# Low-pass token mixing, rotary attention and top-two expert feed-forward layer

A Trainium2 kernel in raw Bass, and a series of changes to it. Each change is traced through the code, then its result is given.

The kernel runs three phases: a front phase over 8 quads of 512 tokens, a routing phase, and an expert phase over gathered tiles of 128 rows. In the front phase the sync engine streams inputs and weights in, the tensor engine multiplies into PSUM, and the scalar, vector and gpsimd engines evacuate, normalise and rotate. Weights are split into a high and a low F32R half, the scalar engine writing the high half and vector or gpsimd subtracting it to leave the low one. The early buffers, `xta` and `xtb` among them, share their bytes with weight buffers that are filled later. Order between engines within a phase comes from explicit semaphores; ring counters are preset by `RING`, so `made(n)` means that item `n` exists and `freed(n)` that item `n - RING` is consumed.

## The inputs

The reference program's inputs, by name, type and shape:

~~~text
x: float32 [16, 16, 16, 192]
L0_conv_W1: float32 [48, 192]
L0_conv_b1: float32 [48]
L0_conv_W2: float32 [192, 48]
L0_conv_b2: float32 [192]
L1_attn_Wq: float32 [192, 192]
L1_attn_bq: float32 [192]
L1_attn_Wk: float32 [192, 16]
L1_attn_bk: float32 [16]
L1_attn_Wv: float32 [192, 16]
L1_attn_bv: float32 [16]
L1_ffn_gate_w: float32 [8, 192]
L1_ffn_gate_bank: float32 [8, 192, 384]
L1_ffn_up_bank: float32 [8, 192, 384]
L1_ffn_down_bank: float32 [8, 384, 192]
~~~

## The kernel

This version passes the check below. Parts that the changes do not touch are left out, as marked.

~~~python
import math
from contextlib import ExitStack
import concourse.bass as bass
from concourse import mybir
F32 = mybir.dt.float32
F32R = mybir.dt.float32r
I32 = mybir.dt.int32
ALU = mybir.AluOpType
ACT = mybir.ActivationFunctionType
AX = mybir.AxisListType
P = 128
IMAGES, SIDE, C = 16, 16, 192
SEQ = SIDE * SIDE
TOKENS = IMAGES * SEQ
DH = 48
DP = 64
CB = C - P
XC = C + 2
HEADS, HD = 12, 16
QW = C + 3 * HD
EXPERTS, HID = 8, 384
TILES = TOKENS // P
QT = 4
QUADS = TILES // QT
HT, HR = 2, 4
LAG = 3
LAG_OUT = LAG + 1
RING = 2
XR = 12
AHEAD = 7
AT_ONCE = 3
YR = XR
SR = PADS = 4
TILES_USED = 2 * TOKENS // P + EXPERTS - 1
TILES_MAX = -(-TILES_USED // XR) * XR
GC = C + CB
ROW = GC + 8
EARLY = (QUADS - 2) * QT
DOWN_AT = {2: (0,), 3: (1, 2), 4: (3, 4), 5: (5, 6), 6: (7,)}
EPS = 1e-5
SCALE = HD ** -0.5
def quad(i, s):
    return RING * i + s
def turned(i, r):
    return i + r // RING, r % RING
def made(n):
    return n + 1 + RING
def freed(n):
    return n + 1
def bcast(ap, axis, n):
    v = ap.unsqueeze(axis)
    shape = list(v.shape)
    shape[axis] = n
    return v.broadcast_to(shape)
def program(nc, x, xT, w1, w2, lowpass, wqkv, cos, sin, gate, wgu, down, tri, ident, iotas, ytab, out):
    rows = nc.dram_tensor("rows", [TOKENS + P, ROW], F32)
    row_tiles = rows[0:TOKENS, :].rearrange("(t p) c -> p t c", p=P)
    with ExitStack() as whole:
        def keep(name, shape, dt=F32):
            return whole.enter_context(nc.sbuf_tensor(name, shape, dt))
        with ExitStack() as over:
            def place(name, shape, dt=F32):
                return over.enter_context(nc.sbuf_tensor(name, shape, dt))
            early = [place("w1a", [P, P]), place("w1b", [CB + 1, P]), place("w2s", [P, C]), place("lp", [P, 2, SEQ]),
                     place("g", [P, RING, 2, 2, DP]), place("g_hi", [P, RING, 2, 2, DP], F32R),
                     place("g_lo", [P, RING, 2, 2, DP], F32R), place("yt", [P, RING, SEQ]),
                     place("yt_hl", [P, RING, 2, SEQ], F32R), place("lp_hi", [P, 2, SEQ], F32R),
                     place("lp_lo", [P, 2, SEQ], F32R), place("w2_hi", [P, C], F32R), place("w2_lo", [P, C], F32R)]
            used = 2 * P + 3 * C + 12 * SEQ + 3 * RING * 4 * DP
            place("room_a", [P, EXPERTS * 6 * C - used + EXPERTS * 2 * HID - TOKENS])
            early.append(place("xta", [P, TOKENS]))
            place("room_b", [P, EXPERTS * 2 * HID - TOKENS])
            early.append(place("xtb", [CB + 1, TOKENS]))
        wd = keep("wd", [P, EXPERTS, 2, 3 * C], F32R)
        wa_hi = keep("wa_hi", [P, EXPERTS, 2 * HID], F32R)
        wb_hi = keep("wb_hi", [P, EXPERTS, 2 * HID], F32R)
        w_lo = keep("w_lo", [P, EXPERTS, 2, 2 * HID], F32R)
        eye = keep("eye", [P, P])
        idx_map = keep("idx_map", [P, TILES_MAX, 2], I32)
        tile_exp = keep("tile_exp", [P, TILES_MAX], I32)
        switch = keep("switch", [P, TILES_MAX], I32)
        xs = keep("xs", [P, TILES, XC])
        shift, rstd = keep("shift", [P, TILES]), keep("rstd", [P, TILES])
        lg = keep("lg", [P, TILES, EXPERTS])
        wqa, wqb = keep("wqa", [P, QW]), keep("wqb", [CB + 2, QW])
        gate_w = keep("gate_w", [P, 6 * EXPERTS])
        cos_t, sin_t = keep("cos_t", [P, QT, 24]), keep("sin_t", [P, QT, 24])
        tables = [(gate_w[:], gate)] + [(dst[:, 2 * h:2 * h + 2, :], src.rearrange("(h p) d -> p h d", p=P))
                                        for dst, src in ((cos_t, cos), (sin_t, sin)) for h in range(2)]
        scattered = [whole.enter_context(nc.semaphore(f"scattered{s}")) for s in range(SR)]
        with ExitStack() as middle:
            choice = [middle.enter_context(nc.sbuf_tensor(n, [P, TILES, EXPERTS], F32)) for n in ("pr", "m1", "m2", "both", "gates", "desc")]
            front_phase(nc, early, xs, shift, rstd, eye, wa_hi, wb_hi, w_lo, wd, wqa, wqb, cos_t, sin_t, gate_w, lg, choice, rows, row_tiles,
                        x, xT, w1, w2, lowpass, wgu, down, ytab, ident, wqkv, tables, iotas[1], out)
            routing_phase(nc, lg, choice, tri, iotas, row_tiles, idx_map, tile_exp, switch, out, scattered)
        expert_phase(nc, eye, rows, out, wa_hi, wb_hi, w_lo, wd, idx_map, tile_exp, switch, scattered)
class Scope:
    def __init__(self, nc, stack, phase):
        self.nc, self.stack, self.phase = nc, stack, phase
    def sb(self, name, shape, dt=F32):
        return self.stack.enter_context(self.nc.sbuf_tensor(f"{self.phase}_{name}", shape, dt))
    def ps(self, name, shape):
        return self.stack.enter_context(self.nc.psum_tensor(f"{self.phase}_{name}", shape, F32))
    def sem(self, name):
        return self.stack.enter_context(self.nc.semaphore(f"{self.phase}_{name}"))
def front_phase(nc, early, xs, shift, rstd, eye, wa_hi, wb_hi, w_lo, wd, wqa, wqb, cos_t, sin_t, gate_w, lg, choice, rows, row_tiles,
                x, xT, w1, w2, lowpass, wgu, down, ytab, ident, wqkv, tables, desc_table, out):
    pr, desc = choice[0], choice[5]
    wa_lo, wb_lo = w_lo[:, :, 0, :], w_lo[:, :, 1, :]
    last = QUADS - 1
    with ExitStack() as stack:
        a = Scope(nc, stack, "front")
        w1a, w1b, w2s, lp, g, g_hi, g_lo, yt, yt_hl, lp_hi, lp_lo, w2_hi, w2_lo, xta, xtb = (v[:] for v in early)
        y_bias, half = a.sb("y_bias", [P, 1]), a.sb("half", [P, 1])
        sel = a.sb("sel", [P, CB + 1])
        xr = a.sb("xr", [P, RING, QT, C])
        xa, xb = a.sb("xa", [P, RING, QT * P]), a.sb("xb", [CB + 2, RING, QT * P])
        ra = a.sb("ra", [P, 6 * P])
        kv, pv = a.sb("kv", [P, RING, QT, QW - C]), a.sb("pv", [P, QT, C])
        ka, kb, kr = a.sb("ka", [P, QT, 24]), a.sb("kb", [P, QT, 24]), a.sb("kr", [P, QT, 24])
        kc, kd, kk = a.sb("kc", [P, QT, HD]), a.sb("kd", [P, QT, HD]), a.sb("kk", [P, RING, QT, HD])
        prod = a.sb("prod", [P, QT, HEADS, HD])
        score, diff = a.sb("score", [P, RING, QT * HEADS]), a.sb("diff", [P, RING, QT * HEADS])
        ex, den = a.sb("ex", [P, RING, QT * HEADS]), a.sb("den", [P, RING, QT * HEADS])
        rec, wt = a.sb("rec", [P, RING, QT * HEADS]), a.sb("wt", [P, RING, QT * HEADS])
        stats, mv = a.sb("stats", [P, RING, QT, 6]), a.sb("mv", [P, RING, QT, 2])
        vtmp, minus = a.sb("vtmp", [P, RING, QT]), a.sb("minus", [P, RING, QT])
        zero = a.sb("zero", [P, ROW])
        ps_w1, ps_f = a.ps("ps_w1", [P, RING, 512]), a.ps("ps_f", [P, RING, 512])
        ps_c = a.ps("ps_c", [P, RING, 2, 512])
        ps_a, ps_b = ps_w1[:, 0], ps_w1[0:CB + 2, 1]
        ps_ra, ps_rb = ps_f[:, 0], ps_f[:, 1]
        ps_q = ps_c
        wide, bias_row, w2_filled, filled = a.sem("wide"), a.sem("bias_row"), a.sem("w2_filled"), a.sem("filled")
        w1_in, consts_in, wq_in, tables_in, desc_in = (a.sem(n) for n in ("w1_in", "consts_in", "wq_in", "tables_in", "desc_in"))
        xt_in = [a.sem(f"xt_in{q}") for q in range(QUADS)]
        x_in = [a.sem(f"x_in{q}") for q in range(QUADS)]
        w_in = [a.sem(f"w_in{e}") for e in range(EXPERTS)]
        down_in = a.sem("down_in")
# ... lines 140 to 163 left out
        with nc.Block() as block:
            @block.sync
            def _(sp):
                def load_turned(q):
                    at = bass.ts(q, QT * P)
                    sp.dma_start(xta[:, at], xT[0:P, at]).then_inc(xt_in[q], 16)
                    sp.dma_start(xtb[0:CB, at], xT[P:C, at]).then_inc(xt_in[q], 16)
                def load_rows(q):
                    sp.dma_start(xs[:, bass.ts(q, QT), :].rearrange("p t c -> p (t c)"),
                                 x[:, bass.ts(q, QT * XC)]).then_inc(x_in[q], 16)
                def load_weights(e):
                    sp.dma_start(w_lo[:, e].rearrange("p b h -> p (b h)").bitcast(F32), wgu[:, e, :]).then_inc(w_in[e], 16)
                sp.wait_ge(wide, 2)
                sp.dma_start(w1a[:, 0:DH], w1[0:P, :]).then_inc(w1_in, 16)
                sp.dma_start(w1b[:, 0:DH], w1[P:C + 1, :]).then_inc(w1_in, 16)
                load_turned(0)
                load_turned(1)
                sp.dma_start(lp, lowpass.rearrange("(h p) s -> p h s", p=P)).then_inc(consts_in, 16)
                sp.wait_ge(w2_filled, 1)
                sp.dma_start(w2s[0:DH + 1, :], w2).then_inc(consts_in, 16)
                sp.dma_start(w2s[DP:DP + DH + 1, :], w2).then_inc(consts_in, 16)
                sp.dma_start(y_bias[:], ytab).then_inc(consts_in, 16)
                load_rows(0)
                load_turned(2)
                sp.dma_start(wqa[:], wqkv[0:P, :]).then_inc(wq_in, 16)
                sp.dma_start(wqb[0:CB, :], wqkv[P:C, :]).then_inc(wq_in, 16)
                sp.dma_start(wqb[CB + 1:CB + 2, :], wqkv[C:C + 1, :]).then_inc(wq_in, 16)
                load_rows(1)
                for q in range(3, QUADS):
                    load_turned(q)
                    load_rows(q - 1)
                    if q > 3:
                        load_weights(q - 4)
                load_rows(last)
                sp.dma_start(eye[:], ident).then_inc(tables_in, 16)
                for dst, src in tables:
                    sp.dma_start(dst, src).then_inc(tables_in, 16)
                for e in range(4, EXPERTS):
                    load_weights(e)
                sp.dma_start(desc[:], desc_table).then_inc(desc_in, 16)
                sp.wait_ge(filled, 3)
                sp.dma_start(rows[TOKENS:TOKENS + P, :], zero[:]).then_inc(stored, 16)
                sp.wait_ge(w2_done, made(last))
                for e in range(EXPERTS):
                    sp.dma_start(wd[:, e, 1, :].bitcast(F32), down[:, e, :]).then_inc(down_in, 16)
                for s in range(RING):
                    sp.sem_inc(rows_out[s], 32)
                for q in range(QUADS):
                    s = q % RING
                    sp.wait_ge(xr_done, made(q))
                    sp.dma_start(row_tiles[:, bass.ts(q, QT), 0:C], xr[:, s]).then_inc(rows_out[s], 16)
                    sp.dma_start(row_tiles[:, bass.ts(q, QT), C:GC], xr[:, s, :, P:C]).then_inc(rows_out[s], 16)
                    sp.wait_ge(res_done, made(q))
                    sp.dma_start(out_tiles[:, bass.ts(q, QT), :], xs[:, bass.ts(q, QT), 0:C]).then_inc(base_out[s], 16)
                sp.wait_ge(stored, 16)
                for s in range(RING):
                    sp.wait_ge(rows_out[s], 32 * (QUADS // RING + 1))
                    sp.wait_ge(base_out[s], 16 * (QUADS // RING))
            @block.tensor
            def _(pe):
                for c in (w1_done, fft_done, w2_done, tr_done, rtr_done, proj_done, lg_mm_done):
                    pe.sem_inc(c, RING)
                def in_product(q):
# ... lines 227 to 229 left out
                    for t in range(QT):
                        at, tile = ps_w1[:, s, t * P:(t + 1) * P], bass.ts(QT * q + t, P)
                        nc.tensor.matmul(at, xta[:, tile], w1a, start=True, stop=False)
                        ins = nc.tensor.matmul(at, xtb[:, tile], w1b, start=False, stop=True)
                    ins.then_inc(w1_done, 1)
                def lowpass_product(q):
# ... lines 236 to 238 left out
                    for h in range(2):
                        hi, lo = (v[:, s, h].rearrange("p m d -> p (m d)") for v in (g_hi, g_lo))
                        nc.tensor.matmul(ps_f[:, s, 0:SEQ], hi, lp_hi[:, h, :], start=(h == 0), stop=False)
                        nc.tensor.matmul(ps_f[:, s, 0:SEQ], hi, lp_lo[:, h, :], start=False, stop=False)
                        ins = nc.tensor.matmul(ps_f[:, s, 0:SEQ], lo, lp_hi[:, h, :], start=False, stop=(h == 1))
                    ins.then_inc(fft_done, 1)
                def out_product(q):
# ... lines 246 to 255 left out
                def column_sums():
                    pe.wait_ge(wq_in, 3 * 16)
                    pe.wait_ge(filled, 2)
                    nc.tensor.matmul(ps_f[0:CB + 1, 1, 0:QW], sel[:], wqa[:], start=True, stop=False)
                    nc.tensor.matmul(ps_f[0:CB + 1, 1, 0:QW], sel[0:CB, :], wqb[0:CB, :], start=False,
                                     stop=True).then_inc(sum_done, 1)
                def turn(q):
# ... lines 263 to 296 left out
                pe.wait_ge(w1_in, 2 * 16)
                pe.wait_ge(bias_row, 1)
                in_product(0)
                in_product(1)
                pe.wait_ge(const_lo_done, 1)
                lowpass_product(0)
                pe.wait_ge(bias_row, 2)
                in_product(2)
                column_sums()
                pe.wait_ge(sum_out, 1)
                lowpass_product(1)
                out_product(0)
                for q in range(3, QUADS):
                    in_product(q)
                    lowpass_product(q - 1)
# ... lines 312 to 321 left out
                pe.wait_ge(added, made(last))
                for n in range(QUADS + LAG_OUT):
                    if n + 1 < QUADS:
                        project(n + 1)
                    if n + 2 < QUADS:
                        turn(n + 2)
                    if n >= LAG_OUT:
                        logits(n - LAG_OUT)
                    if 0 <= n - LAG < QUADS:
                        turn_route(n - LAG)
            @block.scalar
            def _(act):
# ... lines 334 to 345 left out
                def magnitude(q):
# ... lines 347 to 349 left out
                    act.wait_ge(yt_lo_done, freed(q))
                    nc.scalar.activation(yt[:, s, :], ps_f[:, s, 0:SEQ], ACT.Abs, bias=y_bias[:, 0:1])
                    for m in range(2):
                        b = slice(DP * m, DP * (m + 1))
                        ins = nc.scalar.activation(yt_hl[b, s, m, :], ps_f[b, s, 0:SEQ], ACT.Abs, bias=y_bias[b, 0:1])
                    ins.then_inc(abs_done, 1)
                def split(e):
                    act.wait_ge(w_in[e], 16)
                    act.wait_ge(w1_done, made(e))
                    nc.scalar.activation(wa_hi[:, e, :], wa_lo[:, e, :].bitcast(F32), ACT.Copy)
                    nc.scalar.activation(wb_hi[:, e, :], wb_lo[:, e, :].bitcast(F32), ACT.Copy).then_inc(hi_done, 1)
                def split_down(e):
                    nc.scalar.activation(wd[:, e, 0, :], wd[:, e, 1, :].bitcast(F32), ACT.Copy).then_inc(down_hi_done, 1)
                def out_of_psum(q):
# ... lines 364 to 368 left out
                def copy_key_value(q):
                    s = q % RING
                    act.wait_ge(proj_done, made(q))
                    act.wait_ge(pv_done, freed(q))
                    for t in range(QT):
                        ins = nc.scalar.activation(kv[:, s, t, :], ps_q[:, s, t // 2, (t % 2) * QW + C:(t % 2 + 1) * QW],
                                                   ACT.Copy, scale=rstd[:, bass.ds(QT * q + t, 1)])
                    ins.then_inc(kv_done, 1)
                def exponential(q):
                    s = q % RING
                    act.wait_ge(diff_done, made(q))
                    nc.scalar.activation(ex[:, s], diff[:, s], ACT.Exp, scale=SCALE).then_inc(ex_done, 1)
                def copy_logits(q):
                    act.wait_ge(lg_mm_done, made(q))
                    nc.scalar.activation(lg[:, bass.ts(q, QT), :],
                                         ps_rb[:, bass.ds(2 * P, QT * EXPERTS)].rearrange("p (t e) -> p t e", t=QT),
                                         ACT.Copy).then_inc(lg_done, 1)
                def route_out_of_psum(q):
                    act.wait_ge(rtr_done, made(q))
                    nc.scalar.activation(ra[:, 0:4 * P], ps_ra, ACT.Copy)
                    nc.scalar.activation(ra[:, 4 * P:6 * P], ps_rb[:, 0:2 * P], ACT.Copy).then_inc(rev_done, 1)
                def norm_route(q):
                    s = q % RING
                    act.wait_ge(rows_out[s], 32 * (q // RING) + 32)
                    act.wait_ge(rtr_done, freed(q))
                    act.wait_ge(dev_done, made(q))
                    for t in range(QT):
                        at = QT * q + t
                        ins = nc.scalar.activation(xr[:, s, t, :], xs[:, at, 0:C], ACT.Identity, bias=shift[:, bass.ds(at, 1)],
                                                   scale=rstd[:, bass.ds(at, 1)])
                    ins.then_inc(xr_done, 1)
                act.wait_ge(consts_in, 4 * 16)
                act.wait_ge(filled, 1)
                nc.scalar.activation(lp_hi, lp, ACT.Copy)
                nc.scalar.activation(w2_hi, w2s, ACT.Copy).then_inc(const_hi_done, 1)
                gelu(0)
                gelu(1)
                magnitude(0)
                gelu(2)
                act.wait_ge(sum_done, 1)
                nc.scalar.activation(wqb[CB:CB + 1, :], ps_f[CB:CB + 1, 1, 0:QW], ACT.Copy).then_inc(sum_out, 1)
                magnitude(1)
                for q in range(3, QUADS):
                    gelu(q)
                    magnitude(q - 1)
                    if q > 3:
                        split(q - 4)
                magnitude(last)
                out_of_psum(0)
                split(4)
                copy_key_value(0)
                out_of_psum(1)
                for n in range(QUADS + LAG_OUT):
                    if n < QUADS:
                        exponential(n)
                    if n + 1 < QUADS:
                        copy_key_value(n + 1)
                    if n + 2 < QUADS:
                        out_of_psum(n + 2)
                    if n >= LAG_OUT:
                        copy_logits(n - LAG_OUT)
                    if 0 <= n - LAG < QUADS:
                        route_out_of_psum(n - LAG)
                    if n == EARLY // QT + LAG_OUT - 1:
                        act.wait_ge(early_less, 1)
                        nc.scalar.activation(pr[:, 0:EARLY], lg[:, 0:EARLY], ACT.Exp).then_inc(early_ex, 1)
                    if 0 <= n - RING < QUADS:
                        norm_route(n - RING)
                    if n < EXPERTS - 5:
                        split(5 + n)
                    if n == 2:
                        act.wait_ge(down_in, 16 * EXPERTS)
                    for e in DOWN_AT.get(n, ()):
                        split_down(e)
            @block.gpsimd
            def _(pool):
                for c in (in_eps, in_pow, in_dev, pow_done, eps_done, mean_done, dev_done, kk_done, pv_done):
                    pool.sem_inc(c, RING)
                nc.gpsimd.memset(g, 0.0)
                nc.gpsimd.memset(half[:], -0.5).then_inc(filled, 1)
                nc.gpsimd.memset(sel[:, 0:CB], 0.0)
                nc.gpsimd.memset(sel[:, CB:CB + 1], -1.0).then_inc(filled, 1)
                nc.gpsimd.memset(zero[:], 0.0).then_inc(filled, 1)
                pool.wait_ge(filled, 3)
                def in_deviation(q):
                    s, at = q % RING, bass.ts(q, QT)
                    pool.wait_ge(in_mv, made(q))
                    pool.sem_inc(pool_turn, 1)
                    nc.gpsimd.tensor_scalar(vtmp[:, s, :], xs[:, at, C + 1], EPS, None, ALU.add).then_inc(in_eps, 1)
                    pool.wait_ge(in_eps, made(q))
                    pool.sem_inc(pool_turn, 1)
                    nc.gpsimd.tensor_tensor(rstd[:, at], vtmp[:, s, :], half[:, 0:1].broadcast_to([P, QT]),
                                            ALU.pow).then_inc(in_pow, 1)
                    pool.wait_ge(in_pow, made(q))
                    pool.sem_inc(pool_turn, 1)
                    nc.gpsimd.tensor_tensor(xs[:, at, C + 1], vtmp[:, s, :], rstd[:, at], ALU.mult).then_inc(in_dev, 1)
                def split(e):
                    pool.wait_ge(hi_done, e + 1)
                    pool.sem_inc(pool_turn, 1)
                    nc.gpsimd.tensor_tensor(wa_lo[:, e, :], wa_lo[:, e, :].bitcast(F32), wa_hi[:, e, :].bitcast(F32), ALU.subtract)
                def split_down(e):
                    pool.wait_ge(down_hi_done, e + 1)
                    pool.sem_inc(pool_turn, 1)
                    low = wd[:, e, 1, :]
                    nc.gpsimd.tensor_tensor(low, low.bitcast(F32), wd[:, e, 0, :].bitcast(F32), ALU.subtract)
                def rotate_key(q):
                    s = q % RING
                    pool.wait_ge(kv_done, made(q))
                    pool.wait_ge(prod_done, freed(q))
                    pool.sem_inc(pool_turn, 1)
                    nc.gpsimd.tensor_tensor(ka[:], kv[:, s, :, 0:24], cos_t[:], ALU.mult)
                    nc.gpsimd.tensor_tensor(kb[:], kv[:, s, :, 8:32], sin_t[:], ALU.mult).then_inc(rope_step, 1)
                    pool.wait_ge(rope_step, 3 * q + 1)
                    nc.gpsimd.tensor_tensor(kr[:], ka[:], kb[:], ALU.add).then_inc(rope_step, 1)
                    pool.wait_ge(rope_step, 3 * q + 2)
                    nc.gpsimd.tensor_tensor(kc[:], kr[:, :, 0:HD], cos_t[:, :, 0:HD], ALU.mult)
                    nc.gpsimd.tensor_tensor(kd[:], kr[:, :, 8:8 + HD], sin_t[:, :, 0:HD], ALU.mult).then_inc(rope_step, 1)
                    pool.wait_ge(rope_step, 3 * q + 3)
                    nc.gpsimd.tensor_tensor(kk[:, s], kc[:], kd[:], ALU.subtract).then_inc(kk_done, 1)
                def weigh_value(q):
                    s = q % RING
                    pool.wait_ge(wt_done, made(q))
                    pool.wait_ge(res_done, q + RING)
                    pool.sem_inc(pool_turn, 1)
                    w = wt[:, s].rearrange("p (t h) -> p t h", t=QT)
                    for h in range(2):
                        t = slice(2 * h, 2 * h + 2)
                        ins = nc.gpsimd.tensor_tensor(pv[:, t, :].rearrange("p t (h d) -> p t h d", h=HEADS),
                                                      bcast(w[:, t, :], 3, HD),
                                                      bcast(kv[:, s, t, 2 * HD:3 * HD], 2, HEADS), ALU.mult)
                    ins.then_inc(pv_done, 1)
                def deviation(q):
                    s, at = q % RING, bass.ts(q, QT)
                    pool.wait_ge(mv_done, made(q))
                    pool.sem_inc(pool_turn, 1)
                    nc.gpsimd.tensor_scalar(vtmp[:, s, :], mv[:, s, :, 1], EPS, None, ALU.add).then_inc(eps_done, 1)
                    nc.gpsimd.tensor_scalar(minus[:, s, :], mv[:, s, :, 0], -1.0, None, ALU.mult).then_inc(mean_done, 1)
                    pool.wait_ge(eps_done, made(q))
                    pool.sem_inc(pool_turn, 1)
                    nc.gpsimd.tensor_tensor(rstd[:, at], vtmp[:, s, :], half[:, 0:1].broadcast_to([P, QT]),
                                            ALU.pow).then_inc(pow_done, 1)
                    pool.wait_ge(pow_done, made(q))
                    pool.wait_ge(mean_done, made(q))
                    pool.sem_inc(pool_turn, 1)
                    nc.gpsimd.tensor_tensor(shift[:, at], minus[:, s, :], rstd[:, at], ALU.mult).then_inc(dev_done, 1)
                for q in range(QUADS - 1):
                    in_deviation(q)
                    if q > 1:
                        split(q - 2)
                pool.wait_ge(tables_in, 16 * (len(tables) + 1))
                rotate_key(0)
                in_deviation(last)
                for n in range(QUADS):
                    if n + 1 < QUADS:
                        rotate_key(n + 1)
                    weigh_value(n)
# ... lines 525 to 527 left out
                for e in range(5, EXPERTS):
                    split_down(e)
            @block.vector
            def _(dve):
                nc.vector.memset(w1a, 0.0).then_inc(wide, 1)
                nc.vector.memset(w1b, 0.0).then_inc(wide, 1)
                nc.vector.memset(xtb[CB:CB + 1, 0:2 * QT * P], 1.0).then_inc(bias_row, 1)
                nc.vector.memset(w2s, 0.0).then_inc(w2_filled, 1)
                nc.vector.memset(xtb[CB:CB + 1, 2 * QT * P:], 1.0).then_inc(bias_row, 1)
                for c in (g_lo_done, yt_lo_done, added, in_stats, in_mv, prod_done, score_done, diff_done, den_done,
                          rec_done, wt_done, res_done, stats_done, mv_done):
# ... lines 539 to 545 left out
                def yt_low(q):
# ... lines 547 to 549 left out
                    for m in range(2):
                        b, o = slice(DP * m, DP * (m + 1)), slice(DP * (1 - m), DP * (2 - m))
                        ins = nc.vector.tensor_tensor(yt_hl[o, s, m, :], yt[b, s], yt_hl[b, s, m, :].bitcast(F32),
                                                      ALU.subtract)
# ... lines 554 to 573 left out
                def split(e):
                    dve.wait_ge(hi_done, e + 1)
                    nc.vector.tensor_tensor(wb_lo[:, e, :], wb_lo[:, e, :].bitcast(F32), wb_hi[:, e, :].bitcast(F32), ALU.subtract)
                    if e > 4:
                        nc.vector.tensor_tensor(wa_lo[:, e, :], wa_lo[:, e, :].bitcast(F32), wa_hi[:, e, :].bitcast(F32),
                                                ALU.subtract)
                def split_down(e):
                    dve.wait_ge(down_hi_done, e + 1)
                    low = wd[:, e, 1, :]
                    nc.vector.tensor_tensor(low, low.bitcast(F32), wd[:, e, 0, :].bitcast(F32), ALU.subtract)
# ... lines 584 to 628 left out
                yt_low(0)
                for q in range(2, QUADS):
                    g_low(q)
                    yt_low(q - 1)
# ... lines 633 to 636 left out
                split(0)
                for n in range(QUADS):
                    scores(n)
                    if n:
# ... lines 641 to 644 left out
                    if 2 < n:
                        split_down(n - 3)
                residual(last)
                steps = [0]
# ... lines 649 to 663 left out
    def reduce(dst, src, op):
        then(nc.vector.tensor_reduce(dst, src, AX.X, op))
    def over(ap):
        return bcast(ap, 2, EXPERTS)
# ... lines 668 to 695 left out
def routing_phase(nc, lg, choice, tri, iotas, row_tiles, idx_map, tile_exp, switch, out, scattered):
    E, T = EXPERTS, TILES
    pr, m1, m2, both, gates, desc = choice
    with ExitStack() as stack:
# ... lines 700 to 729 left out
        with nc.Block() as block:
            @block.sync
            def _(sp):
                for dst, src in consts:
                    sp.dma_start(dst[:], src).then_inc(consts_in, 16)
                sp.wait_ge(gates_done, 1)
                sp.dma_start(row_tiles[:, :, GC:ROW], gates[:]).then_inc(gates_out, 16)
                sp.wait_ge(gates_out, 16)
            @block.gpsimd
            def _(pool):
                nc.gpsimd.memset(ones[:], 1.0).then_inc(filled, 1)
                nc.gpsimd.memset(zero[:], 0.0).then_inc(filled, 1)
                pool.wait_ge(filled, 2)
                for k in range(PADS):
                    at = TOKENS + k * P
                    nc.gpsimd.dma_start(out[at:at + P, :], zero[:]).then_inc(scattered[k], 16)
                for k in range(PADS):
                    pool.wait_ge(scattered[k], 16)
            @block.scalar
            def _(act):
                act.wait_ge(diff_done, 1)
                nc.scalar.activation(pr[:, EARLY:T], lg[:, EARLY:T], ACT.Exp).then_inc(ex_done, 1)
                act.wait_ge(consts_in, 16 * len(consts))
                def token_at(i, s):
                    q = HR * i + s
                    act.wait_ge(hot_done, q + 1)
                    for k in range(2):
                        for t in range(HT):
                            ins = nc.scalar.activation(hot_a[:, s, k, t, :], hot_j[:, s, k, t, :], ACT.Copy,
                                                       scale=idp[:, k, bass.ds(HT * q + t, 1)])
                    ins.then_inc(hot_a_done, 1)
                with act.Fori(0, TILES // HT // HR) as i:
                    for s in range(HR):
                        token_at(i, s)
            @block.tensor
            def _(pe):
                pe.sem_inc(map_done, HR)
                pe.wait_ge(consts_in, 16 * len(consts))
                pe.wait_ge(chosen, 1)
                pe.wait_ge(filled, 1)
                flat = both[:].rearrange("p t e -> p (t e)")
                nc.tensor.matmul(ps_p[:, 0:T * E], trit[:], flat, start=True, stop=True)
                nc.tensor.matmul(ps_t[:, 0:T * E], ones[:], flat, start=True, stop=True).then_inc(counted, 1)
                for q in range(TILES // HT):
                    s = q % HR
                    pe.wait_ge(hot_a_done, q + 1)
                    for k in range(2):
                        for t in range(HT):
                            ins = nc.tensor.matmul(ps_m[:, 0:TILES_MAX], hot_b[:, s, k, t, :], hot_a[:, s, k, t, :],
                                                   start=(q + k + t == 0), stop=(q + k + t == TILES // HT - 1 + HT))
                    ins.then_inc(map_done, 1)
# ... lines 781 to 788 left out
                def reduce(dst, src, op):
                    then(nc.vector.tensor_reduce(dst, src, AX.X, op))
# ... lines 791 to 839 left out
def expert_phase(nc, eye, rows, out, wa_hi, wb_hi, w_lo, wd, idx_map, tile_exp, switch, scattered):
    with ExitStack() as stack:
# ... lines 842 to 859 left out
        N = TILES_MAX
        REST = TILES_USED - (N - XR)
        with nc.Block() as block:
            @block.gpsimd
            def _(pool):
                def gather(j):
                    slot = j % XR
                    nc.gpsimd.indirect_dma_start(
                        xt[:, slot, :], None, rows.ap(),
                        bass.IndirectOffsetOnAxis(ap=idx_map[:, j, 0:1], axis=0)).then_inc(gathered[slot], 16)
                def scatter(j):
                    pool.wait_ge(y_done, made(j))
                    pool.wait_ge(clear, j + 1)
                    nc.gpsimd.indirect_dma_start(
                        out, bass.IndirectOffsetOnAxis(ap=idx_map[:, j, 1:2], axis=0),
                        y[:, j % YR, :], None, compute_op=ALU.add).then_inc(scattered[j % SR], 16)
                for j in range(AHEAD):
                    if j >= AT_ONCE:
                        pool.wait_ge(xt_done, made(j - AT_ONCE))
                    gather(j)
                for j in range(TILES_USED):
                    scatter(j)
                    if j + AHEAD < TILES_USED:
                        gather(j + AHEAD)
# ... lines 884 to 887 left out
                def expert(i, r):
                    return pe.value_load(tile_exp[0:1, bass.ds(XR * i + r, 1)]) % EXPERTS
# ... lines 890 to 924 left out
                def gate_product(i, r, e):
                    pe.wait_ge(x_lob_done, made(XR * i + r))
                    product(r, e, ps_g, 0, gate_done)
                def up_product(r, e):
                    product(r, e, ps_u, HID, up_done)
# ... lines 930 to 943 left out
                def keep_busy(n):
                    for _ in range(n):
                        nc.tensor.matmul(ps_g[:, 0, 0:HID], wa_hi[:, 0, 0:P], wa_hi[:, 0, 0:HID], start=True, stop=True)
# ... lines 947 to 965 left out
            def _(act):
                for c in (x_hi_done, silu_done, h_hi_done, weighed):
                    act.sem_inc(c, RING)
                def x_high(i, r):
                    j, s = XR * i + r, r % RING
                    act.wait_ge(xt_done, made(j))
                    nc.scalar.activation(x_hi[:, s, :], ps_x[:, 0:2 * P], ACT.Copy).then_inc(x_hi_done, 1)
                def silu(i, r):
                    j, s = XR * i + r, r % RING
                    act.wait_ge(gate_done, made(j))
                    nc.scalar.activation(sg[:, s, :], ps_g[:, s, 0:HID], ACT.Silu).then_inc(silu_done, 1)
                def h_high(i, r):
                    j, s = XR * i + r, r % RING
                    act.wait_ge(ht_done, made(j))
                    nc.scalar.activation(h_hi[:, s, :], ps_h[:, 0:HID], ACT.Copy).then_inc(h_hi_done, 1)
                def weigh(i, r):
                    j, slot, s = XR * i + r, r % XR, r % RING
                    e = act.value_load(tile_exp[0:1, bass.ds(j, 1)]) % EXPERTS
                    act.wait_ge(y_mm, made(j))
                    nc.scalar.activation(yy[:, s].rearrange("p h c -> p (h c)"), ps_y[:, s, 0:2 * C], ACT.Copy,
                                         scale=xt[:, slot, bass.ds(GC + e, 1)]).then_inc(weighed, 1)
                nc.scalar.activation(sg[:, 0, 0:1], eye[:, 0:1], ACT.Silu)
                x_high(0, 0)
                x_high(0, 1)
                silu(0, 0)
                x_high(0, 2)
                h_high(0, 0)
                silu(0, 1)
                for r in range(2, XR + 2):
                    x_high(0, r + 1)
                    h_high(0, r - 1)
                    silu(0, r)
                    weigh(0, r - 2)
                with act.Fori(1, N // XR - 1) as i:
                    for r in range(2, XR + 2):
                        x_high(i, r + 1)
                        h_high(i, r - 1)
                        silu(i, r)
                        weigh(i, r - 2)
                n = N // XR - 1
                for r in range(2, REST + 2):
                    if r + 1 < REST:
                        x_high(n, r + 1)
                    if r - 1 < REST:
                        h_high(n, r - 1)
                    if r < REST:
                        silu(n, r)
                    weigh(n, r - 2)
            @block.vector
            def _(dve):
# ... lines 1016 to 1023 left out
                def x_low(i, r):
                    j, s = XR * i + r, r % RING
                    dve.wait_ge(x_hi_done, made(j))
                    nc.vector.tensor_tensor(x_lo[:, s, :], ps_x[:, 0:P], x_hi[:, s, 0:P].bitcast(F32),
                                            ALU.subtract).then_inc(x_lo_done, 1)
                    b = x_hi[CB:P, s, P:2 * P]
                    nc.vector.tensor_tensor(b, ps_x[CB:P, P:2 * P], b.bitcast(F32), ALU.subtract).then_inc(x_lob_done, 1)
                def hidden(i, r):
                    j, s = XR * i + r, r % RING
# ... lines 1033 to 1073 left out
            def _(sp):
                def landed(j):
                    sp.wait_ge(scattered[j % SR], 16 * (j // SR) + 32)
                def landed_if_switched(j):
                    moved = sp.value_load(may_meet[0:1, j + 1:j + 2], min_val=0, max_val=16)
                    sp.wait_ge(scattered[j % SR], moved + 16 * (j // SR) + 16)
                sp.dma_start(top[:], idx_map[P - 1:P, :, :]).then_inc(top_in, 16)
                sp.sem_inc(clear, 1)
                sp.wait_ge(meet_done, 1)
                for j in range(1, TILES_USED):
                    if j > 1:
                        landed(j - 2)
                    landed_if_switched(j - 1)
                    sp.sem_inc(clear, 1)
                for j in range(TILES_USED - SR, TILES_USED):
                    landed(j)
def kernel(**inputs):
# ... lines 1091 to 1094 left out
    f = np.float32
    get = {k: np.asarray(v) for k, v in inputs.items()}
    x = get["x"].reshape(TOKENS, C)
    line = int((SIDE * SIDE * 0.25) ** 0.5 // 2)
    mask = np.zeros((SIDE, SIDE))
    mask[SIDE // 2 - line:SIDE // 2 + line, SIDE // 2 - line:SIDE // 2 + line] = 1.0
    unit = np.eye(SEQ).reshape(SEQ, SIDE, SIDE)
    spec = np.fft.fftshift(np.fft.fft2(unit, norm="forward"), axes=(-2, -1)) * mask
    low = np.fft.ifft2(np.fft.ifftshift(spec, axes=(-2, -1)), norm="forward").real.reshape(SEQ, SEQ)
    inv = (1.0 / 10000.0 ** (np.arange(0, HD, 2, dtype=f) / f(HD))).astype(f)
    ang = np.arange(SEQ, dtype=f)[:, None] * inv[None, :]
    cos, sin = np.cos(ang).astype(f), np.sin(ang).astype(f)
    rep = lambda v: np.ascontiguousarray(np.broadcast_to(v.astype(f).reshape(1, -1), (P, v.size)))
    p = np.arange(P)
    token = (p[:, None] + P * np.arange(TILES)[None, :] + 1).astype(f)
    iotas = [
        rep(np.arange(P)),
        rep(np.tile(EXPERTS - np.arange(EXPERTS), TILES)),
        rep(np.tile((np.arange(TILES) > 0), EXPERTS)),
# ... lines 1114 to 1117 left out
    ytab = np.zeros((P, 1), f)
    ytab[[DH, DP + DH]] = 1.0
    rows = lambda *v: np.ascontiguousarray(np.concatenate(v, 0))
    wk, bk = get["L1_attn_Wk"], get["L1_attn_bk"]
    wqkv = rows(np.concatenate([get["L1_attn_Wq"], wk, wk, get["L1_attn_Wv"]], 1),
                np.concatenate([get["L1_attn_bq"], bk, bk, get["L1_attn_bv"]])[None, :])
    gate_w = get["L1_ffn_gate_w"].T
    none, blank = np.zeros((CB, EXPERTS), f), np.zeros((P, EXPERTS), f)
    wgu = np.concatenate([get["L1_ffn_gate_bank"], get["L1_ffn_up_bank"]], 2).transpose(1, 0, 2)
    arrays = {
        "x": np.pad(x.reshape(TILES, P, C).transpose(1, 0, 2), ((0, 0), (0, 0), (0, XC - C))).reshape(P, TILES * XC),
        "xT": np.ascontiguousarray(x.T),
        "w1": rows(get["L0_conv_W1"].T, get["L0_conv_b1"][None, :]),
        "w2": rows(get["L0_conv_W2"].T, get["L0_conv_b2"][None, :]),
        "lowpass": low.astype(f),
        "wqkv": wqkv,
        "cos": np.concatenate([cos, cos, cos], 1),
        "sin": np.concatenate([-sin, sin, -sin], 1),
        "gate": np.concatenate([gate_w[0:P], blank,
                                rows(gate_w[P:C], none), rows(none, gate_w[0:CB]),
                                blank, gate_w[CB:C]], 1),
        "wgu": np.ascontiguousarray(np.concatenate([wgu[0:P], rows(wgu[P:C], wgu[P:C])], 2)),
        "down": np.ascontiguousarray(get["L1_ffn_down_bank"].reshape(EXPERTS, 3, P, C).transpose(2, 0, 1, 3)).reshape(P, EXPERTS, 3 * C),
        "tri": np.triu(np.ones((P, P), f), 1),
        "ident": np.eye(P, dtype=f),
# ... lines 1143 to 1146 left out
    ap = {k: nc.dram_tensor(f"in_{k}", v.shape, mb.dt.from_np(v.dtype), kind="ExternalInput").ap()
          for k, v in arrays.items()}
    out = nc.dram_tensor("out_0", (TOKENS + PADS * P, C), mb.dt.float32, kind="ExternalOutput").ap()
    tables = [ap.pop(f"iota{k}") for k in range(len(iotas))]
    program(nc, **ap, iotas=tables, out=out)
    r = run(nc, [{f"in_{k}": v for k, v in arrays.items()}], core_ids=[0])
    return r.results[0]["out_0"][0:TOKENS].reshape(get["x"].shape)
~~~

## The check

Each version is built for the chip and then run in the instruction-level simulator with its race detector on. The run must end, and the outputs must be finite and agree with the reference within bounds. A version can fail by a data race (a PSUM bank conflict among them), a semaphore race, a deadlock, NaN or inf, wrong values, a read of memory that it has not written, or a refusal by the build. The simulator fills memory that was never written with NaN and refuses most reads of bytes that still belong to an earlier tile.

## Change 1, to the kernel above

~~~diff
--- before.py
+++ after.py
@@ -36,7 +36,6 @@
 GC = C + CB
 ROW = GC + 8
 EARLY = (QUADS - 2) * QT
-DOWN_AT = {2: (0,), 3: (1, 2), 4: (3, 4), 5: (5, 6), 6: (7,)}
 EPS = 1e-5
 SCALE = HD ** -0.5
 def quad(i, s):
@@ -436,10 +435,10 @@
                         norm_route(n - RING)
                     if n < EXPERTS - 5:
                         split(5 + n)
-                    if n == 2:
+                    elif n < QUADS:
                         act.wait_ge(down_in, 16 * EXPERTS)
-                    for e in DOWN_AT.get(n, ()):
-                        split_down(e)
+                        for e in ((0, 1), (2, 3), (4, 5), (6,), (7,))[n - (EXPERTS - 5)]:
+                            split_down(e)
             @block.gpsimd
             def _(pool):
                 for c in (in_eps, in_pow, in_dev, pow_done, eps_done, mean_done, dev_done, kk_done, pv_done):
~~~

The change removes `DOWN_AT` and issues the scalar engine's `split_down` calls from an inline tuple at `n` from 3 to 7, with the `down_in` wait in that branch. Two things are to be checked: whether the tuple yields every expert once, in the order that `down_hi_done` counts, and whether the scalar engine reaches each `split_down(e)` without needing work queued behind the `vector` or `gpsimd` wait for it.

`EXPERTS - 5` is 3 and `QUADS` is 8, so `elif n < QUADS:` is taken for `n` from 3 to 7 and the tuple index runs from 0 to 4. It yields 0 and 1, 2 and 3, 4 and 5, 6, 7: eight ascending calls, one `down_hi_done` increment each, on one in-order engine. A count of `e + 1` therefore means that expert `e` is written. `act.wait_ge(down_in, 16 * EXPERTS)` asks for 128, which the sync engine's eight loads supply without awaiting any `split_down`.

Vector calls `split_down(n - 3)`, so it wants expert `e`, from 0 to 4, at step `e + 3`. The scalar engine issues it at step `3 + e // 2`, never a higher number. In that step it awaits `diff_done` for its own quad and `pv_done` and `dev_done` for lower ones, and vector has `scores` of that quad in front of `split_down(e)`. Gpsimd's `split_down` calls for 5 to 7 end its block, so no `pv_done` or `dev_done` increment lies behind them. No circle closes.

Verdict: it passes the check.

Result: the version passed the check.

## Change 2, on top of change 1

~~~diff
--- before.py
+++ after.py
@@ -65,7 +65,7 @@
                      place("g_lo", [P, RING, 2, 2, DP], F32R), place("yt", [P, RING, SEQ]),
                      place("yt_hl", [P, RING, 2, SEQ], F32R), place("lp_hi", [P, 2, SEQ], F32R),
                      place("lp_lo", [P, 2, SEQ], F32R), place("w2_hi", [P, C], F32R), place("w2_lo", [P, C], F32R)]
-            used = 2 * P + 3 * C + 12 * SEQ + 3 * RING * 4 * DP
+            used = 2 * P + 3 * C + 10 * SEQ + 3 * RING * 4 * DP
             place("room_a", [P, EXPERTS * 6 * C - used + EXPERTS * 2 * HID - TOKENS])
             early.append(place("xta", [P, TOKENS]))
             place("room_b", [P, EXPERTS * 2 * HID - TOKENS])
~~~

The change lowers the `SEQ` coefficient in `used` from 12 to 10, which lengthens `room_a` and moves `xta` and `xtb` up by `2 * SEQ` elements per partition. Two things are to be checked: whether `load_weights(0)` writes no bytes of `w_lo` that `xtb` still needs for `in_product(last)`, and whether `split(0)` writes no bytes of `wb_hi` that hold unread columns of `xta`.

The `over` stack closes before the `keep` buffers are placed, so both start at the same byte. `wd`, `wa_hi` and `wb_hi` take 9216, 6144 and 6144 elements per partition, which puts `w_lo` at 21504. With `room_a` 6336 elements long, `xtb` spans 17920 to 22016, and its columns 3584 to 4095, those of the last quad, lie in `w_lo[:, 0]`.

`load_weights(0)` writes 1536 elements from 21504 at `q` of 4. Sync has awaited only `wide` and `w2_filled`, which cover vector's first four memsets. The fifth, `nc.vector.memset(xtb[CB:CB + 1, 2 * QT * P:], 1.0)`, raises `bias_row`, which sync never awaits. Two unordered writes meet on the same bytes: a data race. Even a finished row of ones would be overwritten before `in_product(last)` reads it.

`xta` now ends at 15872 and `wb_hi` begins at 15360. `split(0)` awaits `w1_done` at `made(0)`, and `gelu(4)` in front of it at `made(4)`, which proves nothing past `in_product(4)`, so it can overwrite unread columns. This second fault comes later, since `split(0)` first awaits `w_in[0]` from the racing load.

Verdict: it fails with a data race.

Result: the version failed with a data race.

~~~text
RaceCondition: Single-core race (core 0)
WRITE(w_lo) without proper synchronization with prior op WRITE(xtb) which is DVE instruction #5, but this WRITE is only synchronized with DVE instructions through #4. The current op is SDMA packets on HWDGE queue of SP (qSPDynamicHW) engines 0,1,2,3,4,5,6,7,8,9,10,11,12,13,14,15 (#23 on engine 0).
Prior Instruction I-1397 : DVE Memset out=[dt.float32@xtb_set+263168:[[4096, 1], [1, 3072]]] mode=Const constant=1065353216  update:S[front_bias_row]++1
Current Instruction I-77 :  SP DMACopy out=[dt.float32@w_lo_set:[[12288, 128], [1, 1536]]] in=[dt.float32@in_wgu_set:[[12288, 128], [1, 1536]]] queue=qSPDynamicHW mode=Copy oob_is_err=True cce_op=AluOpType.bypass single_packet=False ant_dge_precooked=True  update:S[front_w_in0]+=16
~~~

## Change 3, to the kernel above

~~~diff
--- before.py
+++ after.py
@@ -66,7 +66,7 @@
                      place("g_lo", [P, RING, 2, 2, DP], F32R), place("yt", [P, RING, SEQ]),
                      place("yt_hl", [P, RING, 2, SEQ], F32R), place("lp_hi", [P, 2, SEQ], F32R),
                      place("lp_lo", [P, 2, SEQ], F32R), place("w2_hi", [P, C], F32R), place("w2_lo", [P, C], F32R)]
-            used = 2 * P + 3 * C + 12 * SEQ + 3 * RING * 4 * DP
+            used = 2 * P + 3 * C + 10 * SEQ + 3 * RING * 4 * DP
             place("room_a", [P, EXPERTS * 6 * C - used + EXPERTS * 2 * HID - TOKENS])
             early.append(place("xta", [P, TOKENS]))
             place("room_b", [P, EXPERTS * 2 * HID - TOKENS])
~~~

The change counts `10 * SEQ` instead of `12 * SEQ` in `used`, so `room_a` grows and `xta`, `room_b` and `xtb` start `2 * SEQ` elements later in each partition. Two things are to be checked: whether `xta` stays clear of each `wb_hi` slice until `in_product` has read its columns, and whether `xtb` ends where `w_lo` begins, so that `load_turned` and `load_weights` write disjoint bytes.

`room_a` becomes 6336 elements, so `xta` spans 11776 to 15872 per partition, while `wb_hi` begins at 9216 + 6144 = 15360. Columns 3584 to 4095 of `xta` thus lie in `wb_hi[:, 0, :]`. The scalar engine's `split(0)` awaits `w1_done` at `made(0)`, that is 3, of which `pe.sem_inc(c, RING)` presets 2. That wait alone proves one product, and the wait of `gelu(4)` in front of it proves those up to `in_product(4)`; the last quad's columns may still be unread. This is a fault, but `split(0)` stands behind `act.wait_ge(w_in[e], 16)`, so a load comes first.

That load is `load_weights(0)`. `xtb` spans 17920 to 22016 and `w_lo` begins at 21504, so 512 columns overlap. Row `CB` of those columns is set by vector's fifth instruction, which signals only `bias_row`. The sync queue has passed `sp.wait_ge(wide, 2)` and `sp.wait_ge(w2_filled, 1)`, raised by vector's first, second and fourth memsets. Nothing orders the fifth before the load, so two writes race on partition 64. `load_turned(7)`, issued three trips later, also writes these columns, on partitions 0 to 63, unordered. The wrong bytes could reach `in_product(last)` on a chip too.

Verdict: it fails with a data race.

Result: the version failed with a data race.

~~~text
RaceCondition: Single-core race (core 0)
WRITE(w_lo) without proper synchronization with prior op WRITE(xtb) which is DVE instruction #5, but this WRITE is only synchronized with DVE instructions through #4. The current op is SDMA packets on HWDGE queue of SP (qSPDynamicHW) engines 0,1,2,3,4,5,6,7,8,9,10,11,12,13,14,15 (#23 on engine 0).
Prior Instruction I-1393 : DVE Memset out=[dt.float32@xtb_set+263168:[[4096, 1], [1, 3072]]] mode=Const constant=1065353216  update:S[front_bias_row]++1
Current Instruction I-77 :  SP DMACopy out=[dt.float32@w_lo_set:[[12288, 128], [1, 1536]]] in=[dt.float32@in_wgu_set:[[12288, 128], [1, 1536]]] queue=qSPDynamicHW mode=Copy oob_is_err=True cce_op=AluOpType.bypass single_packet=False ant_dge_precooked=True  update:S[front_w_in0]+=16
~~~
